# GpSimd expert-row scatters of the routing pipeline: issue order and placement within each step's body

A Trainium2 kernel in raw Bass, reviewed for correctness before it was run.

## The reference

~~~python
import numpy as np
import jax
import jax.numpy as jnp
def _softmax(x, axis=-1):
    return jax.nn.softmax(x, axis=axis)
def _gelu(x):
    return jax.nn.gelu(x, approximate=True)
def _silu(x):
    return jax.nn.silu(x)
def _sigmoid(x):
    return jax.nn.sigmoid(x)
def _layernorm(x, axis=-1, eps=1e-05):
    m = jnp.mean(x, axis=axis, keepdims=True)
    v = jnp.var(x, axis=axis, keepdims=True)
    return (x - m) / jnp.sqrt(v + eps)
def _scatter_add(tgt, idx, src, axis=0):
    return tgt.at[idx].add(src)
def _segment_sum(src, seg, n):
    return jax.ops.segment_sum(src, seg, n)
kernel_name = 'mk_seq_preln_d1_jaxref_r4_e22d92'
def setup_inputs(seed: int=0):
    np.random.seed(seed)
    _w = jnp.asarray
    def _L0_attn_setup():
        import jax, jax.numpy as jnp
        import numpy as np
        NUM_HEADS = 16
        EMBED_DIM = 256
        def _linear_attention(x, Wq, bq, Wk, bk, Wv, bv, Wo, bo):
            B, S, D = x.shape
            H = NUM_HEADS
            hd = D // H
            v = (x @ Wv + bv).reshape(B, S, H, hd)
            q = (x @ Wq + bq).reshape(B, S, H, hd)
            k = (x @ Wk + bk).reshape(B, S, H, hd)
            q = jax.nn.elu(q) + 1.0
            k = jax.nn.elu(k) + 1.0
            qT = q.transpose(1, 0, 2, 3)
            kT = k.transpose(1, 0, 2, 3)
            vT = v.transpose(1, 0, 2, 3)
            s0 = jnp.zeros((B, H, hd, hd), dtype=x.dtype)
            z0 = jnp.zeros((B, H, hd), dtype=x.dtype)
            def step(carry, qkv):
                s, z = carry
                q_i, k_i, v_i = qkv
                s = s + jnp.einsum('bhd,bhm->bhdm', k_i, v_i)
                z = z + k_i
                qs = jnp.einsum('bhd,bhdm->bhm', q_i, s)
                qz = jnp.einsum('bhd,bhd->bh', q_i, z)[..., None]
                return ((s, z), qs / (qz + 1e-06))
            (_, _), values = jax.lax.scan(step, (s0, z0), (qT, kT, vT))
            values = values.transpose(1, 0, 2, 3).reshape(B, S, D)
            return values @ Wo + bo
        key = jax.random.key(seed)
        ks = jax.random.split(key, 6)
        B, S, D = (4, 512, EMBED_DIM)
        sc = 1.0 / np.sqrt(D)
        return {'x': jax.random.normal(ks[0], (B, S, D), dtype=jnp.float32), 'mask': jnp.ones((B, S), dtype=jnp.int32), 'Wq': jax.random.normal(ks[1], (D, D), dtype=jnp.float32) * sc, 'bq': jnp.zeros((D,), dtype=jnp.float32), 'Wk': jax.random.normal(ks[2], (D, D), dtype=jnp.float32) * sc, 'bk': jnp.zeros((D,), dtype=jnp.float32), 'Wv': jax.random.normal(ks[3], (D, D), dtype=jnp.float32) * sc, 'bv': jnp.zeros((D,), dtype=jnp.float32), 'Wo': jax.random.normal(ks[4], (D, D), dtype=jnp.float32) * sc, 'bo': jnp.zeros((D,), dtype=jnp.float32)}
    _L0_attn_in = _L0_attn_setup()
    def _L0_ffn_setup():
        import jax, jax.numpy as jnp
        import numpy as np
        S, B, H, F, E, K = (512, 2, 256, 512, 8, 2)
        def _moe_forward(hidden_states, router_w, w1, b1, w2, b2):
            s, b, h = hidden_states.shape
            T = s * b
            x = hidden_states.reshape(T, h)
            logits = jnp.einsum('th,eh->te', x, router_w)
            topk_logits, topk_idx = jax.lax.top_k(logits, K)
            probs = jax.nn.softmax(topk_logits, axis=-1)
            combine = jnp.zeros((T, E), dtype=x.dtype)
            combine = combine.at[jnp.arange(T)[:, None], topk_idx].add(probs.astype(x.dtype))
            hmid = jnp.einsum('th,efh->etf', x, w1) + b1[:, None, :]
            hmid = jax.nn.gelu(hmid, approximate=False)
            y = jnp.einsum('etf,ehf->eth', hmid, w2) + b2[:, None, :]
            out = jnp.einsum('eth,te->th', y, combine)
            return out.reshape(s, b, h)
        key = jax.random.key(seed)
        ks = jax.random.split(key, 6)
        std = 0.02
        return {'hidden_states': jax.random.normal(ks[0], (S, B, H), dtype=jnp.float32), 'router_w': jax.random.normal(ks[1], (E, H), dtype=jnp.float32) * std, 'w1': jax.random.normal(ks[2], (E, F, H), dtype=jnp.float32) * (1.0 / np.sqrt(H)), 'b1': jnp.zeros((E, F), dtype=jnp.float32), 'w2': jax.random.normal(ks[3], (E, H, F), dtype=jnp.float32) * (1.0 / np.sqrt(F)), 'b2': jnp.zeros((E, H), dtype=jnp.float32)}
    _L0_ffn_in = _L0_ffn_setup()
    _d = {'L0_attn_x': _L0_attn_in['x'], 'L0_attn_mask': _L0_attn_in['mask'], 'L0_attn_Wq': _L0_attn_in['Wq'], 'L0_attn_bq': _L0_attn_in['bq'], 'L0_attn_Wk': _L0_attn_in['Wk'], 'L0_attn_bk': _L0_attn_in['bk'], 'L0_attn_Wv': _L0_attn_in['Wv'], 'L0_attn_bv': _L0_attn_in['bv'], 'L0_attn_Wo': _L0_attn_in['Wo'], 'L0_attn_bo': _L0_attn_in['bo'], 'L0_ffn_router_w': _L0_ffn_in['router_w'], 'L0_ffn_w1': _L0_ffn_in['w1'], 'L0_ffn_b1': _L0_ffn_in['b1'], 'L0_ffn_w2': _L0_ffn_in['w2'], 'L0_ffn_b2': _L0_ffn_in['b2']}
    _x0 = _d['L0_attn_x']
    _d['L0_attn_x'] = jax.random.normal(jax.random.fold_in(jax.random.key(seed), 1), (4, 2048, 256), dtype=_x0.dtype)
    del _x0
    return _d
def reference(L0_attn_x, L0_attn_mask, L0_attn_Wq, L0_attn_bq, L0_attn_Wk, L0_attn_bk, L0_attn_Wv, L0_attn_bv, L0_attn_Wo, L0_attn_bo, L0_ffn_router_w, L0_ffn_w1, L0_ffn_b1, L0_ffn_w2, L0_ffn_b2):
    def _L0_attn_ref(x, mask, Wq, bq, Wk, bk, Wv, bv, Wo, bo):
        import jax, jax.numpy as jnp
        import numpy as np
        NUM_HEADS = 16
        EMBED_DIM = 256
        def _linear_attention(x, Wq, bq, Wk, bk, Wv, bv, Wo, bo):
            B, S, D = x.shape
            H = NUM_HEADS
            hd = D // H
            v = (x @ Wv + bv).reshape(B, S, H, hd)
            q = (x @ Wq + bq).reshape(B, S, H, hd)
            k = (x @ Wk + bk).reshape(B, S, H, hd)
            q = jax.nn.elu(q) + 1.0
            k = jax.nn.elu(k) + 1.0
            qT = q.transpose(1, 0, 2, 3)
            kT = k.transpose(1, 0, 2, 3)
            vT = v.transpose(1, 0, 2, 3)
            s0 = jnp.zeros((B, H, hd, hd), dtype=x.dtype)
            z0 = jnp.zeros((B, H, hd), dtype=x.dtype)
            def step(carry, qkv):
                s, z = carry
                q_i, k_i, v_i = qkv
                s = s + jnp.einsum('bhd,bhm->bhdm', k_i, v_i)
                z = z + k_i
                qs = jnp.einsum('bhd,bhdm->bhm', q_i, s)
                qz = jnp.einsum('bhd,bhd->bh', q_i, z)[..., None]
                return ((s, z), qs / (qz + 1e-06))
            (_, _), values = jax.lax.scan(step, (s0, z0), (qT, kT, vT))
            values = values.transpose(1, 0, 2, 3).reshape(B, S, D)
            return values @ Wo + bo
        return _linear_attention(x, Wq, bq, Wk, bk, Wv, bv, Wo, bo)
    def _L0_ffn_ref(hidden_states, router_w, w1, b1, w2, b2):
        import jax, jax.numpy as jnp
        import numpy as np
        S, B, H, F, E, K = (512, 2, 256, 512, 8, 2)
        def _moe_forward(hidden_states, router_w, w1, b1, w2, b2):
            s, b, h = hidden_states.shape
            T = s * b
            x = hidden_states.reshape(T, h)
            logits = jnp.einsum('th,eh->te', x, router_w)
            topk_logits, topk_idx = jax.lax.top_k(logits, K)
            probs = jax.nn.softmax(topk_logits, axis=-1)
            combine = jnp.zeros((T, E), dtype=x.dtype)
            combine = combine.at[jnp.arange(T)[:, None], topk_idx].add(probs.astype(x.dtype))
            hmid = jnp.einsum('th,efh->etf', x, w1) + b1[:, None, :]
            hmid = jax.nn.gelu(hmid, approximate=False)
            y = jnp.einsum('etf,ehf->eth', hmid, w2) + b2[:, None, :]
            out = jnp.einsum('eth,te->th', y, combine)
            return out.reshape(s, b, h)
        return _moe_forward(hidden_states, router_w, w1, b1, w2, b2)
    x = L0_attn_x
    x = x + _L0_attn_ref(_layernorm(x, axis=-1), L0_attn_mask, L0_attn_Wq, L0_attn_bq, L0_attn_Wk, L0_attn_bk, L0_attn_Wv, L0_attn_bv, L0_attn_Wo, L0_attn_bo)
    x = x + _L0_ffn_ref(_layernorm(x, axis=-1), L0_ffn_router_w, L0_ffn_w1, L0_ffn_b1, L0_ffn_w2, L0_ffn_b2)
    return x
_drawn_inputs = setup_inputs
def setup_inputs(seed=0):
    import zlib
    import numpy as np
    out = dict(_drawn_inputs(seed))
    spreads = {'L0_attn_bq': (0.0, 1.462),
     'L0_attn_bk': (0.0, 2.0),
     'L0_attn_bv': (0.0, 0.1),
     'L0_attn_bo': (0.0, 0.1),
     'L0_ffn_b1': (0.0, 0.1),
     'L0_ffn_b2': (0.0, 0.1)}
    factors = {}
    for name, (base, spread) in spreads.items():
        noise = np.random.default_rng([zlib.crc32(name.encode()), seed]).standard_normal(out[name].shape)
        drawn = base * np.exp(spread * noise) if base else spread * noise
        out[name] = jnp.asarray(drawn.astype(out[name].dtype))
    for name, factor in factors.items():
        out[name] = (out[name] * factor).astype(out[name].dtype)
    return out
~~~

## The kernel before

This version passed the check below.

Parts that the change does not touch are left out, as marked.

~~~python
import math
from contextlib import ExitStack
import concourse.bass as bass
from concourse import mybir
F32, F16, BF16 = mybir.dt.float32, mybir.dt.float16, mybir.dt.bfloat16
I32, U32 = mybir.dt.int32, mybir.dt.uint32
ACT = mybir.ActivationFunctionType
ALU = mybir.AluOpType
AX = mybir.AxisListType
P = 128
B, S, D = 4, 2048, 256
H, HD = 16, 16
E, F = 8, 512
T = B * S
C = 128
STEPS = S // C
KC = D // P
VC = HD + 1
HC = H // KC
PAIRS = H // 2
STACK = 3 * 2 * HD
BIG = 60000.0
FC = F // P
MT = 256
CAP = T + MT
UNITS = (2 * T + E * (P - 1)) // P
FULL = 2 * T // MT
SINGLES = UNITS - 2 * FULL
SPLIT = (SINGLES + 1) // 2
PRE = 4
LEAD = PRE + SPLIT
NT = SPLIT + FULL
NS = SINGLES + FULL
DUMMY_UNITS = 4 * MT
DUMMY = E * CAP
ROWS = DUMMY + E * MT
ROW = D + 4
TOKEN, PROB1, PROB2, FIRST = range(D, ROW)
WS = 16.0
QS = 0.5
EPS = 1e-5
DEN_EPS = 1e-6 * QS * QS
C_IDENT, C_IOTA8, C_CAPS, C_TRI8, C_TILES = 0, 128, 136, 144, 208
C_POW, C_LN, C_PAD = 280, 284, 285
PADS = 2 * (E + 1)
C_TOKEN, C_END = C_PAD + PADS, C_PAD + PADS + STEPS * B
BR = 64
XB = 3
STACKED = 16 * 18
H_TRI, H_ONES, H_IDENT, H_END = 0, 128, 256, 384
B_IDENT, B_MASK, B_BLOCK, B_END = 0, P, P + C, P + C + KC * HC * VC
# ... lines 52 to 55 left out
def constants():
# ... lines 57 to 61 left out
    f[:, C_CAPS:C_CAPS + E] = np.arange(E) * CAP
    f[:, C_TRI8:C_TRI8 + E * E] = (np.arange(E)[:, None] >= np.arange(E)).reshape(-1)
    f[:, C_TILES:C_TILES + NS] = np.arange(NS)
    f[:, C_POW:C_POW + B] = -0.5
    f[:, C_LN] = math.log(QS)
    f[:, C_PAD:C_PAD + PADS] = T + p[:, None] + P * np.arange(PADS)
    f[:, C_TOKEN:] = p[:, None] + (C * np.arange(STEPS)[:, None] + S * np.arange(B)).reshape(-1)
    h = np.zeros((P, H_END), np.float16)
    h[:, H_TRI:H_TRI + P] = p[:, None] < p
    h[:, H_ONES:H_IDENT] = 1
    h[:, H_IDENT:] = np.eye(P)
    b = np.zeros((P, B_END), np.float32)
    b[:, B_IDENT:B_IDENT + P] = np.eye(P)
    b[:, B_MASK:B_MASK + C] = np.where(p[:, None] <= p, 0.0, -1e30)
    b[:, B_BLOCK:] = np.tile(np.repeat(by_pair(p)[:, None] // HD == np.arange(HC), VC, axis=1), (1, KC))
    late = np.arange(STACK, P)
    m = np.zeros((P - STACK, 2, PAIRS * B, C), np.float16)
    m[:, 0] = BIG * (late[:, None] == p)[:, None]
    m[:, 1] = -BIG * (late[:, None] > p)[:, None]
    return f, h, b, m.reshape(P - STACK, 2, PAIRS * B * C)
def build(nc, x, wqkvo, bqk, bv, bo, rw, w1, b1, w2, b2, cf, ch, cb, cm, out):
    qk_dram = nc.dram_tensor("qk_parts", (2, 2, 4, P, B * C), F16, kind="Internal").ap()
    xg_dram = nc.dram_tensor("expert_in", (ROWS, ROW), F32, kind="Internal").ap()
    x_steps = x.rearrange("(b i p) d -> i p b d", b=B, p=C)
    out_steps = out[0:T].rearrange("(b i p) d -> i p b d", b=B, p=C)
    with ExitStack() as ctx:
        def sem(name):
            return ctx.enter_context(nc.semaphore(name))
        def sb(name, shape, dt, where=ctx):
            return where.enter_context(nc.sbuf_tensor(name, shape, dt))
        def ps(name):
            return ctx.enter_context(nc.psum_tensor(name, [P, 512], F32))
# ... lines 94 to 141 left out
        x1 = sb("x1", [P, B, D], F32, att)
        xn2 = sb("xn2", [P, 2, B, ROW], F32, att)
        xn2T = sb("xn2T", [P, 2, KC, C], F32, att)
        lg = sb("lg", [P, B, E], F32, att)
# ... lines 146 to 152 left out
        sel = sb("sel", [P, B, 2, E], F32, att)
        cur = sb("cur", [P, 2, 2 * B], I32, att)
        tails_i = sb("tails_i", [1, E], I32, att)
        ready = sb("ready", [1, 2], F32, att)
# ... lines 157 to 202 left out
        LOGITS, POS, COUNT = KC * C, KC * C + B * E, KC * C + 2 * B * E
# ... lines 204 to 206 left out
        CONSTS = 16 * 6
# ... lines 208 to 239 left out
        slot_done, base_set = sem("slot_done"), sem("base_set")
        scat_out = [sem("scat_out0"), sem("scat_out1")]
        tail_done, tail_out, tab = sem("tail_done"), sem("tail_out"), sem("tab")
        tab_ps, ready_set, lists_ready = sem("tab_ps"), sem("ready_set"), sem("lists_ready")
        TAB_SUMS, TAB = 33, 37
        RT = 11
        def front_of(j, c):
            return 2 * j + c, j + c // 2
        END = STEPS + 3
# ... lines 249 to 317 left out
        def _(sp):
# ... lines 319 to 327 left out
            def body(j, c, front=True, back=True):
# ... lines 329 to 332 left out
                if ro:
                    sp.wait_ge(x1_done, 4 * r + 4)
                    sp.dma_start(out_steps[bass.ds(r, 1)].rearrange("i p b d -> p (i b) d"), x1[:]).then_inc(x1_out, 16)
                if nx:
                    if c >= 2:
                        sp.wait_ge(xn_done, 4 * (i - 2) + 4)
                    sp.wait_ge(ln1_st, 4 * i + 4)
                    sp.dma_start(xs[:, (c + 1) % XB], x_steps[bass.ds(i + 1, 1)].rearrange("i p b d -> p (i b) d")).then_inc(x_in, 16)
                if fr:
                    par = c % 2
# ... lines 343 to 396 left out
                if fr and nx and c > 0:
                    sp.wait_ge(w1_lo, i + 1)
                    sp.dma_start(w1raw[:], w1[:, bass.ds(i * F + F, F)]).then_inc(w1_in, 16)
                if c == 2:
                    sp.wait_ge(pads_set, 4)
                    for n in range(E):
                        sp.dma_start(xg_dram[DUMMY + n * MT:DUMMY + (n + 1) * MT].rearrange("(s p) d -> p s d", p=P),
                                     pads[:]).then_inc(pads_out, 16)
                        sp.dma_start(out[T + (n + 1) * MT:T + (n + 2) * MT].rearrange("(s p) d -> p s d", p=P),
                                     pads[:, :, 0:D]).then_inc(spare_out, 16)
                if c == 3:
                    sp.wait_ge(pads_out, 16 * E)
                    with nc.allow_non_contiguous_dma("one number per row"):
                        sp.dma_start(xg_dram[DUMMY:ROWS, TOKEN:TOKEN + 1].rearrange("(s p) d -> p (s d)", p=P),
                                     dummy_token[:]).then_inc(pads_out, 16)
                if c == STEPS:
# ... lines 413 to 424 left out
            def load(j, c):
# ... lines 426 to 428 left out
                size = P if is_split(j, c) else MT
                rows = [sp.value_load(table[0:1, 0, bass.ds(n, 1)], min_val=0, max_val=ROWS - size) for n in slots(j, c)]
                if c == 0:
                    sp.wait_ge(lists_ready, rows_ready)
                    sp.wait_ge(pads_out, 16 * (E + 1))
                    sp.wait_ge(scat_out[0], 128 * STEPS // 2)
                    sp.wait_ge(scat_out[1], odd_steps)
                if c == PRE:
                    sp.wait_ge(scat_out[1], 128 * STEPS // 2)
                    sp.wait_ge(tail_out, 16 * E)
                if c >= 2:
                    sp.wait_ge(gt_ps, t - 1)
                    sp.wait_ge(meta, t - 1)
                for h, row in enumerate(rows):
                    part = xg[:, c % 2, h:h + 1] if is_split(j, c) else xg[:, c % 2]
                    sp.dma_start(part, xg_dram[bass.ds(row, size), :].rearrange("(s p) d -> p s d", p=P)).then_inc(xg_in[c % 2], 16)
            tiles(sp, load, 0)
        @block.tensor
        def _(pe):
            def split3(out, lhs, rhs, n, parts=((0, 0), (0, 1), (1, 0)), low_wait=None, go_on=False):
                terms = [(a, b_, k) for a, b_ in parts for k in range(n)]
                for t, (a, b_, k) in enumerate(terms):
# ... lines 451 to 454 left out
            def body(j, c, front=True, back=True):
# ... lines 456 to 458 left out
                q, _ = front_of(j, c - 3)
                fr, bk, ro, sc = front and real(j, c), back and real(j, c - 1), real(j, c - 2), real(j, c - 3)
                turn_k = front and real(j, c - 1)
                par, sp_ = c % 2, (c - 1) % 2
# ... lines 463 to 480 left out
                def project(m):
# ... lines 482 to 489 left out
                    split3(pF[m % 2][:], lambda a, k: was[:, a, w, k, k0:k0 + P], lambda a, k: xT[:, a, k], KC,
                           ((0, 0), (1, 0), (0, 1)), (xT_lo, 2 * i + 2) if m == 0 else None).then_inc(qk_ps, 1)
                def values(n):
                    pe.wait_ge(qk_lin, 4 * i + 3 + n)
# ... lines 494 to 573 left out
                def route_transpose(b):
# ... lines 575 to 578 left out
                    for k in range(KC):
                        mm = nc.tensor.transpose(route_bank(c, b)[:, k * C:(k + 1) * C], xn2[:, c % 2, b, k * P:(k + 1) * P], ident)
                    mm.then_inc(xn2T_ps, 1)
                def route_logits(b):
# ... lines 583 to 618 left out
                if turn_k:
                    k_rows(0)
                if sc and c != STEPS + 1:
                    route_positions()
                if c == STEPS + 1:
# ... lines 624 to 702 left out
            def tile(j, c):
                t, th = front_of(j, c)
                def hidden_layer():
                    p1 = (c + 1) % 2
                    experts = [pe.value_load(table[0:1, 1, bass.ds(n, 1)], min_val=0, max_val=E - 1) for n in slots(j, c + 1)]
                    width = P if is_split(j, c + 1) else MT
                    pe.wait_ge(gt_lo, t + 2)
# ... lines 710 to 713 left out
                    for f in range(FC):
                        for h, e in enumerate(experts):
                            c0 = h * P
                            mm = split3(hidden[p1][f // 2][:, (f % 2) * MT + c0:(f % 2) * MT + c0 + width],
                                        lambda a, k: w1s[:, a, bass.ds(e * KC + k, 1), f * P:(f + 1) * P].rearrange("p e f -> p (e f)"),
                                        lambda a, k: gT[:, p1, a, k * MT + c0:k * MT + c0 + width], KC)
                        if f % 2:
# ... lines 721 to 730 left out
                def second_layer():
                    experts = [pe.value_load(table[0:1, 1, bass.ds(n, 1)], min_val=0, max_val=E - 1) for n in slots(j, c)]
                    pe.wait_ge(g_lo, t + 1)
                    if c == 0:
# ... lines 735 to 737 left out
                    for s in range(halves(j, c)):
                        e = experts[s % len(experts)]
                        mm = split3(y_bank[c % 2][:, s * D:(s + 1) * D], lambda a, f: ghl[:, c % 2, a, f, s * P:(s + 1) * P],
                                    lambda a, f: w2s[:, a, bass.ds(e, 1), f].rearrange("p e d -> p (e d)"), FC)
                    mm.then_inc(y_ps, 1)
                if c == -1:
# ... lines 744 to 765 left out
        def _(act):
# ... lines 767 to 788 left out
            def body(j, c, front=True, back=True):
# ... lines 790 to 792 left out
                q, _ = front_of(j, c - 3)
                fr, bk, ro, sc = front and real(j, c), back and real(j, c - 1), real(j, c - 2), real(j, c - 3)
                turn_k, nx = front and real(j, c - 1), front and real(j, c + 1)
                par = c % 2
# ... lines 797 to 852 left out
                def norm2_apply(b):
                    if b == 0:
                        act.wait_ge(ln2_sh, r + 1)
                        if c >= 4:
                            act.wait_ge(scat_out[c % 2], 128 * ((c - 2) // 2))
                    nc.scalar.activation(xn2[:, c % 2, b, 0:D], x1[:, b], ACT.Identity, bias=sh2[:, b:b + 1],
                                         scale=rs2[:, b:b + 1]).then_inc(xn2_done, 1)
                def w1_high(i=i):
                    act.wait_ge(w1_in, 16 * i + 16)
                    nc.scalar.activation(w1s[:, 0, bass.ds(i, 1)].rearrange("p i f -> p (i f)"), w1raw[:], ACT.Copy,
                                         scale=WS).then_inc(w1_hi, 1)
                def top_probability():
# ... lines 865 to 884 left out
                if turn_k:
                    kn_rows(0)
                if sc and c != STEPS + 1:
                    top_probability()
                if c == STEPS + 1:
# ... lines 890 to 982 left out
            for e in range(E):
                row = act.value_load(tails_i[0:1, e:e + 1], min_val=0, max_val=ROWS - MT)
                if e < E - 1:
                    act.dma_start(xg_dram[bass.ds(row, P)], pads[:, 0]).then_inc(tail_out, 16)
                else:
                    act.dma_start(xg_dram[bass.ds(row, MT)].rearrange("(s p) d -> p s d", p=P), pads[:]).then_inc(tail_out, 16)
            act.wait_ge(lists_ready, 1)
            act.wait_ge(tail_out, 16 * E)
# ... lines 991 to 993 left out
            def tile(j, c):
                t, _ = front_of(j, c)
                p1 = (c + 1) % 2
                def gelus():
                    experts = [act.value_load(table[0:1, 1, bass.ds(n, 1)], min_val=0, max_val=E - 1) for n in slots(j, c + 1)]
                    width = P if is_split(j, c + 1) else MT
                    if c + 1 >= 2:
                        act.wait_ge(g_lo, t)
                    for f in range(FC):
                        act.wait_ge(h_ps, 2 * t + 3 + f // 2)
                        for h, e in enumerate(experts):
                            c0 = (f % 2) * MT + h * P
                            nc.scalar.activation(g[:, p1, f, h * P:h * P + width], hidden[p1][f // 2][:, c0:c0 + width], ACT.Gelu,
                                                 bias=b1s[:, bass.ds(e * FC + f, 1)], scale=1.0 / WS).then_inc(gelu, 1)
                def rows_high():
                    act.wait_ge(gt_ps, t + 3)
# ... lines 1010 to 1029 left out
        def _(dve):
            V = nc.vector
# ... lines 1032 to 1056 left out
            def body(j, c, front=True, back=True):
# ... lines 1058 to 1060 left out
                q, qh = front_of(j, c - 3)
                fr, bk, ro, sc = front and real(j, c), back and real(j, c - 1), real(j, c - 2), real(j, c - 3)
                nx = front and real(j, c + 1)
                par, sp_, rp, qp = c % 2, (c - 1) % 2, c % 2, (c - 3) % 2
                def score_lo(b, n):
                    dve.wait_ge(sc_hi, 16 * s + 4 * b + n + 1)
# ... lines 1067 to 1072 left out
                def norm2_apply(b):
                    if b == 0:
                        dve.wait_ge(ln2_rs, r + 1)
                        if c >= 4:
                            dve.wait_ge(scat_out[rp], 128 * rh)
                    V.scalar_tensor_tensor(xn2[:, rp, b, 0:D], x1[:, b], mv2[:, b, 0:1], rs2[:, b:b + 1].to_broadcast([P, D]),
                                           ALU.subtract, ALU.mult).then_inc(xn2_done, 1)
                def norm2_shift():
                    dve.wait_ge(ln2_rs, r + 1)
                    V.scalar_tensor_tensor(sh2[:], mv2[:, :, 0], -1.0, rs2[:], ALU.mult, ALU.mult).then_inc(ln2_sh, 1)
                def attention(b):
                    g = 4 * s + b
                    dve.wait_ge(o_ps, g + 1)
                    o = pO[:, 0:H * VC].rearrange("p (h c) -> p h c", c=VC)
                    V.tensor_scalar(rden[:, 0], o[:, :, HD], DEN_EPS, None, ALU.add).then_inc(den_add, 1)
                    dve.wait_ge(den_add, g + 1)
                    V.reciprocal(rden[:, 1], rden[:, 0]).then_inc(den_rec, 1)
# ... lines 1090 to 1127 left out
                def router():
# ... lines 1129 to 1140 left out
                    link(r, V.tensor_tensor(oh[:].rearrange("p b t e -> p (b t) e"),
                                            cfs[:, C_IOTA8:C_IOTA8 + E].unsqueeze(1).to_broadcast([P, 2 * B, E]),
                                            ixf.rearrange("p b t -> p (b t)").unsqueeze(2).to_broadcast([P, 2 * B, E]), ALU.is_equal))
                    V.tensor_reduce(xn2[:, rp, :, FIRST], ixf[:, :, 0:1], AX.X, ALU.add).then_inc(rt, 1)
                    links[0] += 1
                    with nc.allow_low_precision("0 or 1"):
                        V.tensor_reduce(cnt[:], oh[:].rearrange("p b t e -> p b e t"), AX.X, ALU.add).then_inc(cnt_done, 1)
                def row_data():
                    links[0] = 6
                    V.tensor_reduce(xn2[:, qp, :, TOKEN], cfs[:, bass.ds(q * B + C_TOKEN, B)].unsqueeze(2), AX.X, ALU.add)
                    dve.wait_ge(top_exp, 4 * q + 4)
                    link(q, V.tensor_reduce(pd[:], one_exp[:, :, 0:2], AX.X, ALU.add))
                    link(q, V.reciprocal(one_exp[:, :, 2], pd[:]))
                    V.tensor_reduce(xn2[:, qp, :, PROB1], one_exp[:, :, 2:3], AX.X, ALU.add)
                    V.tensor_reduce(xn2[:, qp, :, PROB2], one_exp[:, :, 1:3], AX.X, ALU.mult)
                def router_slots():
                    dve.wait_ge(pos_ps, q + 1)
# ... lines 1158 to 1162 left out
                    if c >= 5:
                        dve.wait_ge(scat_out[qp], 128 * qh)
                    with nc.allow_low_precision("whole numbers below 2**24"):
                        V.tensor_reduce(cur[:, qp], sel[:].rearrange("p b t e -> p (b t) e"), AX.X, ALU.add).then_inc(slot_done, 1)
                    link(q, V.tensor_tensor(base[:], pR[:, COUNT:COUNT + E], base[:], ALU.add))
                    assert links[0] == RT, links
                def w1_low(i=i):
                    dve.wait_ge(w1_hi, i + 1)
                    V.scalar_tensor_tensor(w1s[:, 1, bass.ds(i, 1)].rearrange("p i f -> p (i f)"), w1raw[:], WS,
                                           w1s[:, 0, bass.ds(i, 1)].rearrange("p i f -> p (i f)"), ALU.mult, ALU.subtract).then_inc(w1_lo, 1)
                def feature(m):
                    dve.wait_ge(qk_neg, 8 * i + 2 * m + 2)
# ... lines 1175 to 1224 left out
                if bk:
                    score_lo(0, 1)
                if sc and c not in (STEPS, STEPS + 1):
                    row_data()
                if bk:
# ... lines 1230 to 1236 left out
                if c == STEPS + 1:
                    V.tensor_scalar(ready[:, 0:1], base[0:1, 0:1], float(PRE * MT), -128.0, ALU.is_ge, ALU.mult).then_inc(ready_set, 1)
                if sc and c not in (STEPS, STEPS + 1):
                    router_slots()
                if bk:
# ... lines 1242 to 1314 left out
            V.tensor_copy(base[:], cfs[:, C_CAPS:C_CAPS + E]).then_inc(base_set, 1)
            V.tensor_scalar(negb[:], bqks[:], -1.0, None, ALU.mult).then_inc(bias_prep, 1)
            V.tensor_scalar(linb[:], bqks[:], QS, None, ALU.mult).then_inc(bias_prep, 1)
            raw = kst[:, 1].bitcast(F32).rearrange("p b c -> p (b c)").rearrange("p (w k n) -> p w k n", w=4, k=KC)
            def attention_weight(w):
# ... lines 1320 to 1336 left out
            dve.wait_ge(ready_set, 1)
            V.tensor_scalar(ready_i[:, 0:1], ready[:, 0:1], float(128 * STEPS // 2), None, ALU.add).then_inc(ready_set, 1)
            V.tensor_scalar(ready_i[:, 1:2], ready[:, 0:1], 1.0 / 128.0, 2.0, ALU.mult, ALU.add).then_inc(lists_ready, 1)
            units, raw_pairs, pair_row, pairs, lone_row, lone = [tiles_f[:, n] for n in range(1, 7)]
            count(V.tensor_tensor(tiles_f[:, 0], base[:], cfs[:, C_CAPS:C_CAPS + E], ALU.subtract))
            settle()
            count(V.tensor_scalar(tiles_i[:, 0], tiles_f[:, 0], float(P - 1), None, ALU.add))
            settle()
            count(V.tensor_scalar(tiles_i[:, 1], tiles_i[:, 0], int(math.log2(P)), None, ALU.logical_shift_right))
            count(V.tensor_scalar(tiles_i[:, 2], tiles_i[:, 0], int(math.log2(MT)), None, ALU.logical_shift_right))
            settle()
            count(V.tensor_copy(tiles_f[:, 1:3].rearrange("p a e -> p (a e)"), tiles_i[:, 1:3].rearrange("p a e -> p (a e)")))
# ... lines 1349 to 1353 left out
            settle()
            count(V.tensor_scalar(upto_pair[:, 1:1 + E], upto_pair[:, 1:1 + E], float(FULL), None, ALU.min))
            settle()
            count(V.tensor_tensor(pairs, upto_pair[:, 1:1 + E], upto_pair[:, 0:E], ALU.subtract))
# ... lines 1358 to 1361 left out
            settle()
            count(V.tensor_scalar(ninth[:, 1:2], ninth[:, 0:1], float(SINGLES), None, ALU.is_gt))
            settle()
            count(V.tensor_tensor(lone[:, E - 1:E], lone[:, E - 1:E], ninth[:, 1:2], ALU.subtract))
# ... lines 1366 to 1373 left out
            count(V.scalar_tensor_tensor(lone_row[:, 0:E - 1], pairs[:, 1:E], float(MT), pair_row[:, 0:E - 1], ALU.mult, ALU.add))
            count(V.tensor_scalar(lone_row[:, E - 1:E], pair_row[:, E - 1:E], float(DUMMY_UNITS), None, ALU.add))
            settle()
            number = cfs[:, C_TOKEN:C_TOKEN + 1]
            count(V.tensor_scalar(past[:, 0:3], uptos, number, None, ALU.is_le))
            count(V.scalar_tensor_tensor(lone_row, lone, -float(P), lone_row, ALU.mult, ALU.add))
            settle()
# ... lines 1381 to 1387 left out
            settle(2)
            count(V.tensor_scalar(first_i[:, 0:1], to_turn[:, 4:5], float(PRE), None, ALU.max))
            settle(2)
            count(V.scalar_tensor_tensor(to_turn[:, 1:2], number, float(P), to_turn[:, 1:2], ALU.mult, ALU.add))
            settle(1)
            count(V.tensor_scalar(first_i[:, 1:2], first_i[:, 0:1], 1, None, ALU.logical_shift_right))
            V.tensor_scalar(experts_wide, sums[:, 0:3:2].unsqueeze(2).to_broadcast([P, 2, P]), float(E - 1), None, ALU.min)
            settle()
            count(V.tensor_tensor(first_i[:, 2:3], first_i[:, 0:1], first_i[:, 1:2], ALU.subtract))
            V.tensor_scalar(to_turn[:, 3:4], first_i[:, 1:2], 32.0, float(added_of(0, LEAD - 1) - 16 * PRE), ALU.mult, ALU.add)
            settle()
            count(V.tensor_scalar(to_turn[:, 2:3], first_i[:, 2:3], 32.0, float(added_of(0, LEAD - 2) - 16 * PRE), ALU.mult, ALU.add))
            assert done[0] == TAB_SUMS, done
            dve.wait_ge(tab_ps, 1)
            count(V.tensor_copy(tile_expert[:], pA[:, 0:NS]))
            count(V.tensor_copy(table[:, 0], pA[0:1, 256:256 + NS]))
            count(V.tensor_copy(table[:, 1], pA[0:1, 0:NS]))
            count(V.tensor_copy(settled[:], pU[0:1, 0:2 * P].rearrange("p (a n) -> p a n", a=2)[:, :, 0:FULL]))
            settle()
            assert done[0] == TAB, done
            w2_low(1)
            def tile(j, c):
                t, th = front_of(j, c)
                if is_tile(j, c + 2):
                    dve.wait_ge(gt_hi, t + 3)
                    n = halves(j, c + 2) * P
                    low_high = [x.rearrange("p (k n) -> p k n", k=KC)[:, :, 0:n] for x in (gT[:, c % 2, 1], rows_T[c % 2][:], gT[:, c % 2, 0])]
                    V.tensor_tensor(*low_high, ALU.subtract).then_inc(gt_lo, 1)
                if c < 0:
                    w2_low(c + 4)
                if is_tile(j, c + 1):
                    p1 = (c + 1) % 2
                    n = halves(j, c + 1) * P
                    dve.wait_ge(g_hi, t + 2)
                    V.tensor_tensor(ghl[:, p1, 1, :, 0:n], g[:, p1, :, 0:n], ghl[:, p1, 0, :, 0:n], ALU.subtract).then_inc(g_lo, 1)
                if is_tile(j, c + 2):
                    dve.wait_ge(xg_in[c % 2], loaded(j, c + 2))
                    if c + 2 >= 1:
                        dve.wait_ge(meta, t + 2)
                    ns = slots(j, c + 2)
                    for h, n in enumerate(ns):
                        mine = tile_expert[:, bass.ds(n, 1)]
                        rows = slice(h, h + 1) if is_split(j, c + 2) else slice(0, 2)
                        V.scalar_tensor_tensor(either[:, 0, rows], xg[:, c % 2, rows, FIRST], mine, xg[:, c % 2, rows, PROB1], ALU.is_equal,
                                               ALU.mult).then_inc(which, 1)
                        V.scalar_tensor_tensor(either[:, 1, rows], xg[:, c % 2, rows, FIRST], mine, xg[:, c % 2, rows, PROB2], ALU.not_equal,
                                               ALU.mult).then_inc(which, 1)
                    n = halves(j, c + 2)
                    V.tensor_copy(row_token[:, bass.ds(t + 2, 1), 0:n].rearrange("p t s -> p (t s)"), xg[:, c % 2, 0:n, TOKEN])
                    dve.wait_ge(which, which_of(j, c + 2))
                    V.tensor_tensor(row_prob[:, bass.ds(t + 2, 1), 0:n].rearrange("p t s -> p (t s)"), either[:, 0, 0:n], either[:, 1, 0:n],
                                    ALU.add).then_inc(meta, 1)
                if is_tile(j, c):
                    experts = [dve.value_load(table[0:1, 1, bass.ds(n, 1)], min_val=0, max_val=E - 1) for n in slots(j, c)]
                    dve.wait_ge(y_ps, t + 1)
                    if c == 0:
                        dve.wait_ge(b2_in, 16)
                    if c >= 2:
                        dve.wait_ge(added[c % 2], added_of(j, c - 2))
                    for h, e in enumerate(experts):
                        rows, n = (slice(h, h + 1), 1) if is_split(j, c) else (slice(0, 2), 2)
                        V.scalar_tensor_tensor(yt[:, c % 2, rows], y_bank[c % 2][:].rearrange("p (s d) -> p s d", s=2)[:, rows], 1.0 / WS,
                                               b2s[:, bass.ds(e, 1)].to_broadcast([P, n, D]), ALU.mult, ALU.add).then_inc(y_biased, 1)
                    dve.wait_ge(y_biased, biased_of(j, c))
                    for s in range(halves(j, c)):
                        weight = row_prob[:, bass.ds(t, 1), s:s + 1].rearrange("p t s -> p (t s)")
                        V.tensor_scalar(yt[:, c % 2, s], yt[:, c % 2, s], weight, None, ALU.mult).then_inc(y_done, 1)
            tiles(dve, tile)
        @block.gpsimd
        def _(pool):
            G = nc.gpsimd
            def rstd(i, ve, rs, made, done, power=cfs[:, C_POW:C_POW + B]):
                pool.wait_ge(made, i + 1)
                G.tensor_tensor(rs[:], ve[:], power, ALU.pow).then_inc(done, 1)
            def body(j, c, front=True, back=True):
                i, _ = front_of(j, c)
                s, _ = front_of(j, c - 1)
                r, _ = front_of(j, c - 2)
                q, qh = front_of(j, c - 3)
                fr, bk, ro, sc = front and real(j, c), back and real(j, c - 1), real(j, c - 2), real(j, c - 3)
                nx = front and real(j, c + 1)
                par, sp_, qp = c % 2, (c - 1) % 2, (c - 3) % 2
                def feature(m):
                    pool.wait_ge(qk_neg, 8 * i + 2 * m + 2)
                    pool.wait_ge(qk_lin, 4 * i + m + 1)
                    if c >= 2 and m == 0:
                        pool.wait_ge(o_ps, 4 * (i - 1))
                    G.tensor_tensor(feature_rows(m, par), et[:, m % 2], lt[:, m % 2], ALU.add).then_inc(qk_f, 1)
                def low(m):
                    pool.wait_ge(qk_hi, 4 * i + m + 1)
                    G.tensor_tensor(qkhl[:, m // 2, KC + m % KC], feature_rows(m, par), qkhl[:, m // 2, m % KC], ALU.subtract).then_inc(qk_lo, 1)
                def state_add(b):
                    g = 4 * s + b
                    pool.wait_ge(ut_done, g + 1)
                    pool.wait_ge(o_ps, g + 1)
                    sb_ = state[:, b].rearrange("p k n -> p (k n)")
                    G.tensor_tensor(sb_, sb_, ut[:, b % 2], ALU.add).then_inc(state_new, 1)
                def scatter(b, p=qp):
                    if b == 0:
                        pool.wait_ge(slot_done, q + 1)
                        carry_wait(pool)
                    for t in range(2):
                        G.indirect_dma_start(xg_dram, bass.IndirectOffsetOnAxis(ap=cur[:, p, 2 * b + t:2 * b + t + 1], axis=0),
                                             xn2[:, p, b], None).then_inc(scat_out[p], 16)
                def v_low(i=i):
                    par = 0 if c == 1 and front else c % 2
                    pool.wait_ge(v_hi, i + 1)
                    G.tensor_tensor(vhl[:, par, 1].rearrange("p b n -> p (b n)"), v[:, par].rearrange("p b h c -> p (b h c)"),
                                    vhl[:, par, 0].rearrange("p b n -> p (b n)"), ALU.subtract).then_inc(v_lo, 1)
                if fr and c < 2:
                    if c == 0:
                        rstd(1, ve1, rs1, ln1_ve, ln1_rs)
                    else:
                        v_low(0)
                    return
                if 4 <= c <= STEPS:
                    for b in (2, 3):
                        scatter(b, 1 - qp)
                if fr:
                    feature(0)
                if c == STEPS + 1:
                    scatter(0)
                if ro:
                    rstd(r, ve2, rs2, ln2_ve, ln2_rs)
                if fr:
                    feature(1)
                    low(0)
                    feature(2)
                    low(1)
                if bk:
                    state_add(0)
                if fr:
                    feature(3)
                    low(2)
                    low(3)
                if nx and c >= 2 or c == 1:
                    rstd(i + 1, ve1, rs1, ln1_ve, ln1_rs)
                if sc and c != STEPS + 1:
                    scatter(0)
                if bk:
                    state_add(1)
                    state_add(2)
                if sc:
                    scatter(1)
                if sc and c >= STEPS:
                    scatter(2)
                    scatter(3)
                if fr or c == 1:
                    v_low()
                if bk:
                    state_add(3)
                if c == 2:
                    pool.wait_ge(pads_set, 4)
                    for n in range(2):
                        G.dma_start(out[T + n * P:T + (n + 1) * P], pads[:, n, 0:D]).then_inc(added[n], ADDED0)
            G.memset(lg[:, 0, 0:B], -0.5).then_inc(pow_set, 1)
            pool.wait_ge(ones_set, 5)
            G.memset(qst[0:STACK, 0].bitcast(F32).rearrange("p a b c -> p (a b c)"), 0.0).then_inc(qst_zero, 1)
            pool.wait_ge(pow_set, 1)
            rstd(0, ve1, rs1, ln1_ve, ln1_rs, lg[:, 0, 0:B])
            pool.wait_ge(cf_in, 16)
            pool.wait_ge(consts_in, CONSTS)
            iterations(pool, body)
            def tile(j, c):
                t, _ = front_of(j, c)
                if not is_tile(j, c):
                    return
                if not is_lead(j, c):
                    even, odd = [pool.value_load(settled[0:1, n, bass.ds(t - SPLIT, 1)], min_val=added_of(0, LEAD - 2 + n),
                                                 max_val=ADDED0 + 16 * (NT + 1)) for n in range(2)]
                if c == 0:
                    pool.wait_ge(x1_out, 16 * STEPS)
                    pool.wait_ge(pads_out, 16 * (E + 1))
                    pool.wait_ge(spare_out, 16 * E)
                elif c >= 2:
                    pool.wait_ge(added[c % 2], added_of(j, c - 2))
                pool.wait_ge(meta, t + 1)
                n = halves(j, c)
                G.tensor_copy(to_token[:, c % 2, 0:n], row_token[:, bass.ds(t, 1), 0:n].rearrange("p t s -> p (t s)")).then_inc(token_copy, 1)
                if not is_lead(j, c):
                    pool.wait_ge(added[0], even)
                    pool.wait_ge(added[1], odd)
                elif c >= 1:
                    pool.wait_ge(added[(c - 1) % 2], added_of(j, c - 1))
                pool.wait_ge(token_copy, t + 1)
                pool.wait_ge(y_done, done_of(j, c))
                carry_wait(pool)
                for s in range(n):
                    if is_split(j, c) and s:
                        pool.wait_ge(added[c % 2], added_of(j, c) - 16)
                    G.indirect_dma_start(out, bass.IndirectOffsetOnAxis(ap=to_token[:, c % 2, s:s + 1], axis=0), yt[:, c % 2, s],
                                         None, compute_op=ALU.add).then_inc(added[c % 2], 16)
            pool.wait_ge(tab, TAB)
            tiles(pool, tile, 0)
            for n in range(2):
                pool.wait_ge(added[n], added_of(0, NT - 2 + n))
def kernel(**inputs):
    import numpy as np
    import concourse.bacc as bacc
    from concourse.bass_utils import run_bass_kernel_spmd
    a = {k.split("_", 2)[2]: np.asarray(val) for k, val in inputs.items()}
    f, h, b, m = constants()
    data = {
        "x": a["x"].reshape(T, D),
        "wqkvo": np.stack([by_pair(a["Wq"]), by_pair(a["Wk"]), a["Wv"], a["Wo"]]),
        "bqk": np.concatenate([by_pair(a["bq"]), by_pair(a["bk"])]).reshape(4, P).T,
        "bv": a["bv"].reshape(1, D),
        "bo": a["bo"].reshape(1, D),
        "rw": a["router_w"].T,
        "w1": a["w1"].reshape(E, F, KC, P).transpose(3, 0, 2, 1).reshape(P, E * KC * F),
        "b1": a["b1"].reshape(E * FC, P).T,
        "w2": a["w2"].reshape(E, D, FC, P).transpose(3, 0, 2, 1).reshape(P, E * FC * D),
        "b2": a["b2"].reshape(1, E * D),
        "cf": f,
        "ch": h,
        "cb": b.astype(mybir.dt.np(BF16)),
        "cm": m,
    }
    nc = bacc.Bacc("TRN2", target_bir_lowering=False, num_devices=1)
    arrays, args = {}, []
    for name, val in data.items():
        arrays[name] = np.ascontiguousarray(val)
        args.append(nc.dram_tensor(name, arrays[name].shape, mybir.dt.from_np(arrays[name].dtype), kind="ExternalInput").ap())
    args.append(nc.dram_tensor("out", (T + (E + 1) * MT, D), F32, kind="ExternalOutput").ap())
    build(nc, *args)
    got = run_bass_kernel_spmd(nc, [arrays], core_ids=[0])
    return got.results[0]["out"][0:T].reshape(B, S, D)
~~~

## The change

The change stops carrying half of a step's scatters over into the next pipeline iteration. In the steady state, all eight indirect DMAs of step `q` are issued one at a time through `scatter_one`, between the feature, low-part, state and value instructions. This is meant to keep descriptor generation from holding up GpSimd arithmetic in one long burst. The last iterations keep whole `scatter(b)` calls.

~~~diff
--- before.py
+++ after.py
@@ -1481,15 +1481,17 @@
                     pool.wait_ge(ut_done, g + 1)
                     pool.wait_ge(o_ps, g + 1)
                     sb_ = state[:, b].rearrange("p k n -> p (k n)")
                     G.tensor_tensor(sb_, sb_, ut[:, b % 2], ALU.add).then_inc(state_new, 1)
-                def scatter(b, p=qp):
-                    if b == 0:
+                def scatter_one(b, t):
+                    if b == 0 and t == 0:
                         pool.wait_ge(slot_done, q + 1)
                         carry_wait(pool)
+                    G.indirect_dma_start(xg_dram, bass.IndirectOffsetOnAxis(ap=cur[:, qp, 2 * b + t:2 * b + t + 1], axis=0),
+                                         xn2[:, qp, b], None).then_inc(scat_out[qp], 16)
+                def scatter(b):
                     for t in range(2):
-                        G.indirect_dma_start(xg_dram, bass.IndirectOffsetOnAxis(ap=cur[:, p, 2 * b + t:2 * b + t + 1], axis=0),
-                                             xn2[:, p, b], None).then_inc(scat_out[p], 16)
+                        scatter_one(b, t)
                 def v_low(i=i):
                     par = 0 if c == 1 and front else c % 2
                     pool.wait_ge(v_hi, i + 1)
                     G.tensor_tensor(vhl[:, par, 1].rearrange("p b n -> p (b n)"), v[:, par].rearrange("p b h c -> p (b h c)"),
@@ -1499,11 +1501,9 @@
                         rstd(1, ve1, rs1, ln1_ve, ln1_rs)
                     else:
                         v_low(0)
                     return
-                if 4 <= c <= STEPS:
-                    for b in (2, 3):
-                        scatter(b, 1 - qp)
+                single = sc and c < STEPS
                 if fr:
                     feature(0)
                 if c == STEPS + 1:
                     scatter(0)
@@ -1511,32 +1511,49 @@
                     rstd(r, ve2, rs2, ln2_ve, ln2_rs)
                 if fr:
                     feature(1)
                     low(0)
+                if single:
+                    scatter_one(0, 0)
+                if fr:
                     feature(2)
                     low(1)
                 if bk:
                     state_add(0)
+                if single:
+                    scatter_one(0, 1)
                 if fr:
                     feature(3)
                     low(2)
                     low(3)
+                if single:
+                    scatter_one(1, 0)
                 if nx and c >= 2 or c == 1:
                     rstd(i + 1, ve1, rs1, ln1_ve, ln1_rs)
-                if sc and c != STEPS + 1:
+                if single:
+                    scatter_one(1, 1)
+                if c == STEPS:
                     scatter(0)
                 if bk:
                     state_add(1)
+                if single:
+                    scatter_one(2, 0)
+                if bk:
                     state_add(2)
-                if sc:
+                if single:
+                    scatter_one(2, 1)
+                if sc and c >= STEPS:
                     scatter(1)
-                if sc and c >= STEPS:
                     scatter(2)
                     scatter(3)
                 if fr or c == 1:
                     v_low()
+                if single:
+                    scatter_one(3, 0)
                 if bk:
                     state_add(3)
+                if single:
+                    scatter_one(3, 1)
                 if c == 2:
                     pool.wait_ge(pads_set, 4)
                     for n in range(2):
                         G.dma_start(out[T + n * P:T + (n + 1) * P], pads[:, n, 0:D]).then_inc(added[n], ADDED0)
~~~

## The check

The check is the build for the chip, then a run in the instruction-level simulator with its race detector on. The run must end, and the outputs must be finite and agree with the reference within bounds. The ways it can end:

A. it passes
B. a data race: two accesses to the same memory (SBUF, PSUM or DRAM) that nothing orders, a PSUM bank conflict among them
C. a semaphore race: a wait that different increments can meet, or an increment or clear that is not ordered with a wait and can change what the wait sees
D. deadlock or hang: instructions wait on each other for ever, whether the build finds the cycle, the simulator stops, or the run times out
E. NaN or inf turns up in an output or on the way
F. wrong values: finite, but they differ from the reference by more than the check allows
G. a read of memory that was never written or still holds another tile's data, or an access out of bounds
H. the build refuses the kernel: no space, an operand or instruction that the hardware rules do not allow, or a check of the builder such as low-precision accumulation
I. the chip stops the program with an error

## The review, before the run

**Steady state, c = 3..15.** `single = sc and c < STEPS` gives (0,0), (0,1), (1,0), (1,1), (2,0), (2,1), (3,0), (3,1). That is eight DMAs of 16, so 128 per step on `scat_out[qp]`, as before.
- The first one waits on `slot_done, q + 1`. The other seven follow it on the same engine, so they need no new wait.
- Reuse of `cur` is guarded by `dve.wait_ge(scat_out[qp], 128 * qh)`. For q = 5, qh = 2, which covers steps 1 and 3.
- Reuse of `xn2` is guarded by `128 * rh`, which likewise counts whole earlier steps of that parity. Both stay correct, and the DMAs now finish earlier.

**Earlier blocking on `slot_done`.** GpSimd now blocks after `low(0)`, before `feature(2)` and `state_add(0)`.
- `et` has two slots, so m = 2 and m = 3 need only `feature(0)` and `feature(1)`, which are already issued.
- A cycle would need VectorE to want, before `router_slots`, something that GpSimd now issues only after that wait, such as `qk_f` of m = 2 or `state_new` of b = 0. The visible order does not suggest that, but part of it is left out. Small risk.

**Operands.** The shapes, offsets and indirect DMA form are unchanged. `carry_wait` still follows the only explicit wait of the scatters.

**Drain iterations.** `END = STEPS + 3`, so c reaches 18, and step 15 is handled at c = 18 (`q = c - 3`).
- c = 16, q = 13: `if c == STEPS: scatter(0)`, then 1, 2, 3. Eight DMAs.
- c = 17, q = 14: the early `if c == STEPS + 1: scatter(0)`, then 1, 2, 3. Eight DMAs.
- c = 18, q = 15: `single` is false and neither `scatter(0)` condition holds. Only `if sc and c >= STEPS` fires, with batches 1, 2, 3. Six DMAs.

The old condition `if sc and c != STEPS + 1` included c = 18. The new `if c == STEPS` does not. This place deserves the least trust, because two things are lost with that call.

**Lost wait.** `pool.wait_ge(slot_done, q + 1)` sits only in the (0,0) case, so step 15 has no wait on `slot_done` 16. At c = 18 `fr`, `bk` and `ro` are false and nothing else stalls GpSimd. It goes straight from step 14's scatters to reading `cur[:, 1, 2:8]` and `xn2[:, 1, 1..3]`.
- Normalisation of r = 15 writes that `xn2` half at c = 17, after GpSimd's own `rstd(15)`. The last things GpSimd waited for are `slot_done` 15 and `ln2_ve` 16, and both precede those writes.
- The later FIRST, TOKEN and PROB writes and the new `cur` of step 15 are also unordered against these DMAs.
- Six scatters of step 14 stand between `rstd(15)` and the stray ones, so the `xn2` writes have probably just happened when the stray reads come. That is a read against an unordered write. The reverse order would also be a race.
- The indices read would be those of step 13, so rows would also land in the wrong DRAM slots.

**Semaphore mixing.** VectorE waits for `scat_out[1]` ≥ 896 (seven odd steps). The stray step-15 increments are no longer behind that wait, so in principle they could stand in for unfinished step-13 DMAs. The Trainium skill's page "DMA: Bandwidth & Descriptors" warns that DMAs in flight on one semaphore can fill each other's counts. These increments come only when the DMA completes, after its data access.

**Lost count.** `scat_out[1]` ends at 7·128 + 96 = 992. SP's `if c == PRE: sp.wait_ge(scat_out[1], 128 * STEPS // 2)` needs 1024 and can never pass. This hang is certain if nothing stops the run sooner. It comes later than the race: with about 2048 rows per expert, `base[0]` exceeds 1024, `odd_steps` is 896, and the first four tiles can load before SP blocks.

**Safe.** `v_low`, `state_add` and `rstd` keep their own waits. The pad and spare-row DMAs at c == 2 are unchanged. No new on-chip memory is used.

With the race detector on, the unordered access to `xn2` or `cur` should be reported before the hang.

Chances: A 2%, B 60%, C 11%, D 22%, E 1%, F 2%, G 1%, H 1%, I 0%.

Forecast: B

## The result

The version failed with a data race.

~~~text
RaceCondition: Single-core race (core 0)
WRITE(xn2) without proper synchronization with prior op READ(xn2) that updates scat_out1 to 928, but this WRITE only waited on scat_out1 >= 896. The prior op is SDMA packets on SWDGE queue 0 (qPoolDynamic) engines 0,1,2,3,4,5,6,7,8,9,10,11,12,13,14,15 (#123 on engine 0).
Prior Instruction I-19503 :  PL DMACopy out=[dt.float32@expert_in_set:[[260, 69632], [1, 260]]] in=[dt.float32@xn2_set+1300:[[2080, 128], [1, 260]], dt.int32@cur_set+11:[[16, 128], [1, 1]], R[Pool_last_index_19501]] queue=qPoolDynamic mode=Copy oob_is_err=True cce_op=AluOpType.bypass single_packet=False ant_dge_precooked=False  update:S[scat_out1]+=16
Current Instruction I-17860 : DVE TensorScalarPtr out=[dt.float32@xn2_set+1300:[[2080, 128], [1, 256]]] in=[dt.float32@x1_set+256:[[1024, 128], [1, 256]], dt.float32@mv2_set+3:[[12, 128], [1, 1]], dt.float32@rs2_set+1:[[4, 128], [0, 256]]] op0=AluOpType.subtract reverse0=False op1=AluOpType.mult reverse1=False apply_transpose=False is_tensor_scalar_addr=False is_scalar_tensor_tensor=True is_tensor_tensor_scan=False negate_second_output=False  update:S[xn2_done]++1
~~~

## The repair

A later version passed the same check. Against the failing version:

~~~diff
--- before.py
+++ after.py
@@ -1525,19 +1525,19 @@
                     feature(3)
                     low(2)
                     low(3)
                 if single:
                     scatter_one(1, 0)
                 if nx and c >= 2 or c == 1:
                     rstd(i + 1, ve1, rs1, ln1_ve, ln1_rs)
                 if single:
                     scatter_one(1, 1)
-                if c == STEPS:
+                if sc and c in (STEPS, STEPS + 2):
                     scatter(0)
                 if bk:
                     state_add(1)
                 if single:
                     scatter_one(2, 0)
                 if bk:
                     state_add(2)
                 if single:
                     scatter_one(2, 1)
~~~

## Why

The change rewrote the condition that issues batch 0 of a step. Before, `if sc and c != STEPS + 1:` called `scatter(0)` in every scattering iteration except c = 17, which has its own earlier call. After, batch 0 comes from `single = sc and c < STEPS`, from `if c == STEPS:`, or from `if c == STEPS + 1:`. With `END = STEPS + 3` the drain also has c = 18, where q = c - 3 = 15. None of the three conditions covers c = 18, while `if sc and c >= STEPS` still issues `scatter(1)`, `scatter(2)` and `scatter(3)`.

The lost call held the only explicit wait of the step's scatters: `pool.wait_ge(slot_done, q + 1)` runs only for b == 0 and t == 0. Step 15's remaining six DMAs therefore started without waiting for `slot_done` 16. At c = 17 GpSimd waits for `slot_done` 15 and, in `rstd(15)`, for `ln2_ve` 16. Both come before step 15's normalised rows are written. Nothing in the visible c = 18 path stops it afterwards.

The message carries the count:
- Seven odd steps (1 to 13) leave `scat_out1` at 7·128 = 896.
- The first stray DMA, batch 1 with t = 0, takes it to 912. The second, batch 1 with t = 1, takes it to 928.
- The reported DMA reads `cur_set+11`. One parity of `cur` is 8 wide, so 11 = 8 + 2·1 + 1, which is parity 1, b = 1, t = 1.
- It reads `xn2_set+1300` = 1040 + 260, which is parity 1, batch 1.

Had batch 0 been issued, 928 would have belonged to batch 0, t = 1. That it belongs to batch 1 shows that two DMAs were missing.

The other side is the VectorE `V.scalar_tensor_tensor(xn2[:, rp, b, 0:D], ...` of `norm2_apply(1)`. Its wait of 896 is `128 * rh` with rh = 7, and parity 1 makes that r = 15, at c = 17. That wait is for the scatter reads of the odd steps up to 13, the last scatters that should read this half before the write. It cannot cover a step 15 read, which belongs after the write. The checker took the DMA as the prior operation: step 15's scatter read its rows before they were normalised.

The repair changes one line, to `if sc and c in (STEPS, STEPS + 2):`. The `STEPS + 2` entry does all the work. It brings back `scatter(0)` at c = 18, and with it the wait for `slot_done` 16 ahead of all eight DMAs. It also restores the two missing DMAs, so the odd count ends at 1024. This is a cure, since both the ordering and the data return. The added `sc and` changes nothing at c = 16, where step 13 is real. All steady-state `scatter_one` calls stay as they were, and that version passed, so the new interleaving was not the fault.

Had the run gone on, `scat_out1` would have ended at 7·128 + 96 = 992, and SP's `sp.wait_ge(scat_out[1], 128 * STEPS // 2)` needs 1024. That hang was not run.

The evidence does not settle why the checker named the DMA at 928 and not the one at 912. The body of `carry_wait` and VectorE's full order at c = 17 are left out.

## On a chip

Yes, by the code, though no chip run is shown: step 15's scatters could send stale rows or use step 13's slots, batch 0 of that step is never scattered, and SP would wait for 1024 on a semaphore that ends at 992. The Trainium skill's page "Trainium Architecture — The Big Picture" says that engines are ordered only by semaphores and that unsynchronised access to the same memory is a real hazard.

## The review in hindsight

The forecast was right in letter and cause. The deciding step was counting the drain iteration by iteration, up to "c = 18, q = 15: `single` is false and neither `scatter(0)` condition holds", and then noticing that the wait on `slot_done` went with the call. The review also ranked the race ahead of the certain hang, as the run did.

One guess was off: "the `xn2` writes have probably just happened when the stray reads come". The tool reported the read as prior and the write as current. VectorE's `dve.wait_ge(scat_out[rp], 128 * rh)` is there to hold VectorE's step 15 writes until step 13's DMAs have completed. GpSimd only has to issue six DMAs between `rstd(15)` and the stray ones, with no completion wait visible, so a late write was plausible from the printed code. The review did add that the reverse order would also be a race, so the letter did not depend on the guess.

The doubt about GpSimd blocking earlier on `slot_done` was fairly called a small risk. The repaired version keeps that placement and passes.

## What to carry to other kernels

When one condition of a software pipeline is split into several, tabulate every iteration, drain included, and count the calls in each. Here one drain iteration, c = 18, fell outside `c < STEPS`, `c == STEPS` and `c == STEPS + 1`. If the wait for a group sits only in its first member, dropping that member takes that wait away from all the others as well. Compare each semaphore's final total with the largest wait on it: 992 against 1024 shows the missing DMAs without a run.
